# A change to a kernel

A Trainium2 kernel in raw Bass. Each change is traced through the code before it is run; then its result is given, and at the end why.

## The inputs

From the reference program:

~~~python
kernel_name = 'mk_decoder_postln_d1_seqx_r8_4365b9'
~~~

The reference program's inputs, by name, type and shape:

~~~text
x: float32 [8, 128, 128]
ctx_1024: float32 [8, 77, 128]
L0_attn_w_qkv: float32 [128, 3072]
L0_attn_w_conv: float32 [16, 1, 13, 1]
L0_attn_w_fc: float32 [1024, 128]
L0_attn_b_fc: float32 [128]
L0_ffn_gate_w: float32 [128, 8]
L0_ffn_w1: float32 [8, 128, 512]
L0_ffn_b1: float32 [8, 512]
L0_ffn_w2: float32 [8, 512, 128]
L0_ffn_b2: float32 [8, 128]
~~~

## The kernel

This version passes the check below. Parts that the changes do not touch are left out, as marked.

~~~python
from contextlib import ExitStack
import concourse.bass as bass
from concourse import mybir
F32 = mybir.dt.float32
U32 = mybir.dt.uint32
ALU = mybir.AluOpType
ACT = mybir.ActivationFunctionType
AX_X = mybir.AxisListType.X
P = 128
B, N, D = 8, 128, 128
H, DH = 16, 64
M = 32
L = N // M
ITERS = 6
K = 13
S = 77
E, F = 8, 512
FK = F // P
# ... lines 19 to 24 stand in the diff
PV_BANKS = (1, 2, 5)
QM_BANKS = (6, 7, 0)
CT_BANKS = (7, 0, 3, 4)
NB = B * N // P + E - 1
EPS = 1e-5
BANK = 512
QKL_BANKS = (6, 7, 0, 1, 4, 5, 6, 7)
WT_BANKS = (4, 5, 0, 1, 6, 7)
GG_VECTOR = (5, 7, 9, 11, 13, 15)
U_VECTOR = (0, 2)
U_SCALAR = (1, 3, 4, 5, 6, 7)
GG_SCALAR = tuple(h for h in range(H) if h not in GG_VECTOR)
ROW = D + 2
NS = 4
LOADS = ((NS, 6), (0, NS), (6, NB))
POWERS = NB - 2
# ... lines 41 to 55 left out
def program(nc, x, ctx_in, w_qkv, w_conv, w_fc, b_fc, gate_w, w1, b1, w2, b2, out):
    ctx = ExitStack()
    with ctx:
        def sb(name, shape, dtype=F32):
            return ctx.enter_context(nc.sbuf_tensor(name, shape, dtype))
        def sem(name):
            return ctx.enter_context(nc.semaphore(name))
        banks = ctx.enter_context(nc.psum_tensor("banks", [P, 8, BANK], F32))
        bank = [banks[:, i, :] for i in range(8)]
# ... lines 65 to 68 left out
        xT = sb("xT", [P, B * N])
        wqkv = sb("wqkv", [P, 3 * H * DH])
        WT = sb("WT", [P, 3, PAIRS, D])
        wfc = sb("wfc", [P, PAIRS, D])
        NV = sb("NV", [P, H, D])
        qkl = sb("qkl", [P, PAIRS, 2, B * M])
        GG = sb("GG", [P, B, 2, H, M])
        A1 = sb("A1", [P, B, H, M])
        E3 = sb("E3", [P, B, HG, N])
        E3T = sb("E3T", [P, 2, BANK])
        YT = sb("YT", [P, 2, BANK])
# ... lines 80 to 84 left out
        Tt = sb("Tt", [P, H, N])
        taps = sb("taps", [H, K])
        tapr = sb("tapr", [H, 2 * P - 1])
# ... lines 88 to 95 left out
        before = sb("before", [P, P])
# ... lines 97 to 99 left out
        block_no = sb("block_no", [1, NB])
        slot_u = sb("slot_u", [P, B], U32)
        expert_u = sb("expert_u", [1, NB], U32)
        number_u = sb("number_u", [P, NB], U32)
# ... lines 104 to 106 left out
        gg_flat = GG[:].rearrange("p b w h m -> p (b w h m)")
        b1T3 = b1T[:].rearrange("p (e k) -> p e k", e=E)
        U = gg_flat[:, 4096:8192].rearrange("p (b g d) -> p b g d", b=B, g=HG)
        CT = A1[:].rearrange("p b h m -> p (b h m)").rearrange("p (b g n) -> p b g n", b=B, g=HG)
        W = A2T
        xTr = GB[:].rearrange("p g m -> p (g m)").rearrange("p (b n) -> p b n", b=B)
        R = E3
        v_flat = V[:].rearrange("p g w m -> p (g w m)")
        gx = v_flat[0:S, 0:1024].rearrange("p (b n) -> p b n", b=B)
        w2s = E3[:].rearrange("p b g n -> p (b g n)").rearrange("p (e k d) -> p e k d", e=E, k=FK)
# ... lines 117 to 125 left out
        chosen = [A1[:].rearrange("p b h m -> p (b h m)")[:, BANK * n:BANK * n + NS * P] for n in range(2, 8)]
        chosen += [YT[:, n, 0:NS * P] for n in range(2)]
        qk_flat = qkl[:].rearrange("p a w c -> p (a w c)")
        xs = WT[:].rearrange("p w a d -> p (w a d)")[:, 0:NB * ROW].rearrange("p (j c) -> p j c", j=NB)
        xsT = qk_flat[:, 0:NB * P].rearrange("p (j t) -> p j t", j=NB)
        ys = qk_flat[:, NB * P:2 * NB * P].rearrange("p (j d) -> p j d", j=NB)
# ... lines 132 to 137 left out
        in_wfc, in_ctx, in_taps, in_bfc = sem("in_wfc"), sem("in_ctx"), sem("in_taps"), sem("in_bfc")
        in_ffn, in_b1, taps_out, in_T = sem("in_ffn"), sem("in_b1"), sem("taps_out"), sem("in_T")
        zero_done, ident_ready, const_ready = sem("zero_done"), sem("ident_ready"), sem("const_ready")
        taps_zero, taps_rev, taps_ready, xb_ready = (sem("taps_zero"), sem("taps_rev"), sem("taps_ready"),
                                                     sem("xb_ready"))
        ve, ac = sem("vector_step"), sem("scalar_step")
        xT_mm, xT_ready, xl_ready = sem("xT_mm"), sem("xT_ready"), sem("xl_ready")
        xTr_ready = sem("xTr_ready")
        qkl_mm, qkl_even, qkl_odd = sem("qkl_mm"), sem("qkl_even"), sem("qkl_odd")
        sim2_mm, sim2_shift, sim2_exp = sem("sim2_mm"), sem("sim2_shift"), sem("sim2_exp")
        A2_ready, A2T_ready = sem("A2_ready"), sem("A2T_ready")
        WT_mm, WT_ready = sem("WT_mm"), sem("WT_ready")
        GG_mm, GG_scalar, GG_vector = sem("GG_mm"), sem("GG_scalar"), sem("GG_vector")
        peak_ready, peak_mm, cinv_ready, c_mm, c_ready = (sem("peak_ready"), sem("peak_mm"), sem("cinv_ready"),
                                                          sem("c_mm"), sem("c_ready"))
# ... lines 153 to 162 stand in the diff
        GB_ready = sem("GB_ready")
        PV_mm, MM_ready, QM_mm, V_ready = sem("PV_mm"), sem("MM_ready"), sem("QM_mm"), sem("V_ready")
        Q_ready = [sem(f"Q_ready{n}") for n in range(RING)]
        U_mm, U_vector, U_scalar = sem("U_mm"), sem("U_vector"), sem("U_scalar")
        attn_mm, var_ready, std_ready, x1_ready = sem("attn_mm"), sem("var_ready"), sem("std_ready"), sem("x1_ready")
        x1T_mm, x1T_ready, cs_mm, gx_ready, xa_mm = (sem("x1T_mm"), sem("x1T_ready"), sem("cs_mm"), sem("gx_ready"),
                                                     sem("xa_mm"))
        x2_ready, res_ready, gsum_ready, gwc_ready = sem("x2_ready"), sem("res_ready"), sem("gsum_ready"), sem("gwc_ready")
        ctxg_mm, ctxe_ready, nmr_ready = sem("ctxg_mm"), sem("ctxe_ready"), sem("nmr_ready")
        gate_scaled, gate_exp, weight_ready = sem("gate_scaled"), sem("gate_exp"), sem("weight_ready")
        counting_ready, slot_no_ready, chosen_ready, sorted_mm = (sem("counting_ready"), sem("slot_no_ready"),
                                                                  sem("chosen_ready"), sem("sorted_mm"))
        in_gate, pos_ready, number_ready = sem("in_gate"), sem("pos_ready"), sem("number_ready")
# ... lines 176 to 178 left out
        slot_ready, expert_ready, carry_ready = sem("slot_ready"), sem("expert_ready"), sem("carry_ready")
        xs_zero, xs_cleared, xs_sent = sem("xs_zero"), sem("xs_cleared"), sem("xs_sent")
        xs_loaded = [sem(f"xs_loaded{n}") for n in range(len(LOADS))]
        xsT_mm, xsT_ready = sem("xsT_mm"), sem("xsT_ready")
        xsT_early = [sem("xsT_early0"), sem("xsT_early1")]
        up_mm, h_ready, down_mm, ys_ready = sem("up_mm"), sem("h_ready"), sem("down_mm"), sem("ys_ready")
        down_read, slot_var, slot_rstd, slot_std, rows_sent = (sem("down_read"), sem("slot_var"), sem("slot_rstd"),
                                                               sem("slot_std"), sem("rows_sent"))
        w1_in = [sem(f"w1_in{n}") for n in range(W1_SLOTS)]
        b2_in = [sem(f"b2_in{n}") for n in range(B2_SLOTS)]
        padded = nc.dram_tensor("padded_taps", (H, 2 * P - 1), F32)
        xs_dram = nc.dram_tensor("sorted_tokens", (NB * P, ROW), F32)
        toeplitz = bass.AP(padded, 0, [[1, P], [2 * P - 1, H], [1, N]])
# ... lines 192 to 199 stand in the diff
                        ("nb0", E), ("nb", E), ("start", E), ("base", E), ("cum", 2 * E), ("room", E), ("move", E),
                        ("carry", (1 + HB) * E), ("over", HB * E),
                        ("slots", HB * E), ("slot", B), ("bexp", NB)):
            cols[name] = (at, n)
            at += n
        assert at <= 1440
        def stat(name, lo=0, n=None):
            a, k = cols[name]
            return st[:, a + lo:a + lo + (k if n is None else n)]
        steps = ITERS * CH
        def ring(k):
            return slice(GC * (k % RING), GC * (k % RING) + GC)
        def expert_numbers(engine, lo, hi):
# ... lines 213 to 223 left out
        def GG_stored(h):
            if h in GG_VECTOR:
                return GG_vector, GG_VECTOR.index(h) + 1
            return GG_scalar, GG_SCALAR.index(h) + 1
# ... lines 228 to 231 left out
        def _(sp):
# ... lines 233 to 239 left out
            sp.dma_start(bfc, b_fc.rearrange("(a d) -> a d", a=1).broadcast_to([P, D])).then_inc(in_bfc, 16)
# ... lines 241 to 254 left out
            def second_bias(j):
                if j >= B2_SLOTS:
                    sp.wait_ge(down_read, j - B2_SLOTS + 1)
                sp.dma_start(b2b[:, j % B2_SLOTS, :], b2.rearrange("(a e) d -> a e d", a=1).broadcast_to([P, E, D])[:, experts[j], :]
# ... lines 259 to 275 left out
            for j in range(EARLY + 2, NB):
# ... lines 277 to 279 left out
            sp.wait_ge(rows_sent, 16 * NB)
        @block.gpsimd
        def _(pool):
# ... lines 283 to 298 left out
            for j in range(NB):
                nc.gpsimd.memset(block_no[:, j:j + 1], float(P * j)).then_inc(route_const, 1)
            pool.wait_ge(route_const, 3 + NB)
# ... lines 302 to 310 left out
            nc.gpsimd.tensor_scalar(tapr[:, P - 1:P], tapr[:, P - 1:P], 1.0, None, ALU.add).then_inc(taps_ready, 1)
            pool.wait_ge(ident_ready, 1)
            for q in range(4):
                eye = ident[quad(q), quad(q)]
                nc.gpsimd.tensor_scalar(eye_a[quad(q), :], eye, ONE_S, None, ALU.mult).then_inc(const_ready, 1)
            pool.wait_ge(const_ready, 1 + E + 4)
            nc.gpsimd.tensor_copy(res[:, 0:D], ident[:]).then_inc(res_ready, 1)
            nc.gpsimd.memset(res[:, DE - 1:DE], 1.0 / D).then_inc(res_ready, 1)
            pool.wait_ge(xT_ready, 2)
            nc.gpsimd.tensor_copy(xTr, xT[:].rearrange("p (b n) -> p b n", b=B)[:, :, ::-1]).then_inc(xTr_ready, 1)
            pool.wait_ge(in_bfc, 16)
            nc.gpsimd.tensor_tensor(xb[:], x_sb[:], bfc.unsqueeze(1).broadcast_to([P, B, D]), ALU.add
                                    ).then_inc(xb_ready, 1)
            pool.wait_ge(c_ready, 1)
# ... lines 325 to 336 stand in the diff
                    pool.wait_ge(V_ready, k + 1)
                else:
                    pool.wait_ge(V_ready, 2 * (k // 2 + 1))
                if k >= RING:
                    pool.wait_ge(MM_ready, k - RING + 2)
# ... lines 342 to 347 stand in the diff
            for n in range(NS):
                nc.gpsimd.tensor_scalar(slot_no[:, P * n:P * n + P], counting[:], float(P * n), None, ALU.add
                                        ).then_inc(slot_no_ready, 1)
            pool.wait_ge(pos_ready, 1)
            for b in range(B):
                nc.gpsimd.tensor_scalar(x2e[:, b, D + 1:ROW], stat("pos"), float(N * b) - NO_ROW, None, ALU.add
                                        ).then_inc(number_ready, 1)
            pool.wait_ge(minus_half, 1)
            def deviation(n):
                lo = HB * (n % 2)
                pool.wait_ge(var_ready, n + 1)
                nc.gpsimd.tensor_tensor(stat("rstd", lo, HB), stat("sd", lo, HB), stat("mhalf").broadcast_to([P, HB]),
                                        ALU.pow).then_inc(std_ready, 1)
            def sort_rows(n, lo, hi):
# ... lines 362 to 376 left out
            def slot_deviation(j):
                pool.wait_ge(slot_var, j + 1)
                nc.gpsimd.tensor_tensor(stat("rstd", j, 1), stat("sd", j, 1), stat("mhalf"), ALU.pow
                                        ).then_inc(slot_rstd, 1)
            slot_deviation(0)
            for j in range(NB):
# ... lines 383 to 386 left out
                nc.gpsimd.indirect_dma_start(out=out.rearrange("b n d -> (b n) d"),
                                             out_offset=bass.IndirectOffsetOnAxis(number_u[:, j:j + 1], 0),
                                             in_=ys[:, j, :], in_offset=None, bounds_check=B * N - 1,
                                             oob_is_err=False).then_inc(rows_sent, 16)
        @block.tensor
        def _(pe):
# ... lines 393 to 421 left out
            def sim2(hg):
                pe.wait_ge(qkl_even, hg + 1)
                pe.wait_ge(qkl_odd, hg + 1)
                for b in range(B):
                    for h in range(4 * hg, 4 * hg + 4):
                        k = slice(DH * (h % 2), DH * (h % 2) + DH)
                        c = ((b % 4) * HG + hg) * M
                        i = mm(bank[2 + b // 4][quad(h % 4), c:c + M], qkl[k, h // 2, 0, M * b:M * b + M],
                               qkl[k, h // 2, 1, M * b:M * b + M], start=True, stop=True)
                    if hg == HG - 1 and b % 4 == 3:
# ... lines 432 to 440 left out
            sim2(HG - 1)
# ... lines 442 to 445 left out
            for h in range(H):
# ... lines 447 to 452 left out
                k = slice(DH * (h % 2), DH * (h % 2) + DH)
# ... lines 454 to 461 left out
            def scale():
                pe.wait_ge(const_ready, 1)
                pe.wait_ge(cinv_ready, 1)
                mm(bank[3][:, 256:257], ones[:], stat("cinv")[0:1, :], start=True, stop=True).then_inc(c_mm, 1)
            def head_values(n, first, second):
                for p in range(4 * n, 4 * n + 4):
                    for w in range(2):
                        k = slice(DH * w, DH * w + DH)
# ... lines 470 to 477 left out
            def small_transposes():
# ... lines 479 to 481 left out
                pe.wait_ge(route_const, 3 + NB + E)
# ... lines 483 to 491 left out
            def first_of(k, n, q):
                g = GC * (k % RING) + n
                return mm(bank[PV_BANKS[k % RING]][quad(q), 64 * n:64 * n + 64], V[quad(q), g, 0, :], V[quad(q), g],
                          start=True, stop=True)
            def second_of(k, n, q):
                g = GC * (k % RING) + n
                return mm(bank[QM_BANKS[k % RING]][quad((q + 2) % 4), 64 * n:64 * n + 64], Q[quad(q), g, :],
# ... lines 499 to 515 left out
            def convolution(b):
                for h in range(H):
                    i = mm(bank[CT_BANKS[b % 4]][quad(h % 4), N * (h // 4):N * (h // 4) + N], A1[:, b, h, :], Tt[:, h, :],
# ... lines 519 to 527 left out
            pe.wait_ge(GG_scalar, len(GG_SCALAR))
            pe.wait_ge(GG_vector, len(GG_VECTOR))
            pe.wait_ge(xTr_ready, 1)
            for s in range(B + 5):
                if s < B:
                    if s >= 2:
                        pe.wait_ge(sim1_shift, s - 1)
                    mm(bank[1 + s % 2][:], xTr[:, s, :], GG[:, s, 0].rearrange("p h m -> p (h m)"),
                       start=True, stop=True).then_inc(sim1_mm, 1)
                    if s == 0:
                        peaks()
                    if s >= 2:
                        pe.wait_ge(exp3_done, HG * (s - 1))
                    for g in range(HG):
                        i = mm(bank[5 + s % 2][:, N * g:N * g + N], GG[:, s, 1, 4 * g:4 * g + 4].rearrange("p h m -> p (h m)"),
                               xT[:, N * s:N * s + N], start=True, stop=True)
                    i.then_inc(sim3_mm, 1)
                if s == 0:
                    scale()
                    pe.wait_ge(NV_ready, 1)
                    pe.wait_ge(in_b1, 16)
                    small_transposes()
                if s == 1:
                    pe.wait_ge(A2T_ready, 1)
                    pe.wait_ge(c_ready, 2)
                    squares(0)
                if s == 2:
                    pe.wait_ge(ctxT_ready, 1)
                    head_values(1, 0, 4)
                if s == 3:
                    pe.wait_ge(NV_ready, 2)
                    squares(1)
# ... lines 560 to 566 stand in the diff
                        i = tr(bank[7][:, P * g:P * g + P], E3[:, b, g, :], ident[:])
                    i.then_inc(E3T_mm, 1)
                if 4 <= s < B + 4:
                    b = s - 4
                    pe.wait_ge(E3T_ready, b + 1)
                    if b >= 1:
                        pe.wait_ge(YT_ready, b)
                    mm(bank[0][:], x_sb[:, b, :], E3T[:, b % 2, :], start=True, stop=True).then_inc(YT_mm, 1)
                if s >= 5:
                    b = s - 5
                    pe.wait_ge(YT_ready, b + 1)
                    if b < 2:
                        pe.wait_ge(V_ready, 2 * (b + 1))
                    if b >= 2:
                        pe.wait_ge(R_ready, b - 1)
                    for h in range(H):
# ... lines 583 to 585 left out
                if s == B + 1:
                    pe.wait_ge(sim1_shift, B)
# ... lines 588 to 593 left out
            pe.wait_ge(exp3_done, HG * B)
            pe.wait_ge(in_T, 16)
            for b in range(B):
                pe.wait_ge(A1_ready, b + 1)
                if b in (2, 3):
                    pe.wait_ge(R_ready, B + b - 3)
# ... lines 600 to 603 left out
            with pe.Fori(0, steps // RING):
                for i in range(RING):
# ... lines 606 to 610 left out
            def values(b):
                if b == 3:
                    pe.wait_ge(CT_ready, B)
                if b >= 4:
                    pe.wait_ge(*U_stored(b - 4))
                for g in range(HG):
                    for q in range(4):
                        i = mm(bank[b % 4][quad(q), D * g:D * g + D], W[quad(q), HG * b + g, :],
                               R[quad(q), b, g, :], start=True, stop=True)
                i.then_inc(U_mm, 1)
            def attention_output(b):
                pe.wait_ge(*U_stored(b))
                for g in range(HG):
                    i = mm(bank[4 + b // 4][:, D * (b % 4):D * (b % 4) + D], CT[:, b, g, :], U[:, b, g, :],
                           start=(g == 0), stop=(g == HG - 1))
                if b % 4 == 3:
# ... lines 627 to 633 stand in the diff
                attention_output(b)
            for b in halves[1]:
                values(b)
            attention_output(4)
            attention_output(5)
            def transposed(src, ready, n, done):
                for b in halves[n]:
                    pe.wait_ge(ready, b + 1)
                    i = tr(bank[n][:, N * (b % 4):N * (b % 4) + N], src[:, b, :], ident[:])
                i.then_inc(done, 1)
            def context_scores(n):
                pe.wait_ge(x1T_ready, n + 1)
                for b in halves[n]:
                    i = mm(bank[2 + n][0:S, N * (b % 4):N * (b % 4) + N], ctxT[:, b, :], xTn[:, N * b:N * b + N],
# ... lines 648 to 656 left out
            def residual(n, lo=0, hi=HB):
                for b in halves[n][lo:hi]:
                    mm(xa_of(b), xTn[:, N * b:N * b + N], res[:], start=(b % 2 == 0), stop=False)
# ... lines 660 to 666 left out
            def earlier_half():
                for b in range(HB):
                    mm(bank[1][:, 0:width], ones_pp[:],
                       stat("gm0", (HB + b) * E, E).unsqueeze(1).broadcast_to([P, 1 + HB, E]), start=(b == 0), stop=False)
# ... lines 671 to 727 left out
            for s in range(NB + 2):
                if NS <= s < NB:
                    tokens_transposed(s)
                    down(s - 2)
                if s < NB:
# ... lines 733 to 745 left out
                if NS <= s and len(experts) < NB:
                    experts += expert_numbers(mybir.EngineType.PE, len(experts), len(experts) + 1)
                if 2 <= s < NS or s >= NB:
                    down(s - 2)
        @block.scalar
        def _(act):
            for i in range(2):
                act.wait_ge(xl_ready, i + 1)
                nc.scalar.copy(xT[:, BANK * i:BANK * (i + 1)], bank[i][:]).then_inc(xT_ready, 1)
            def weights_transposed(n):
                act.wait_ge(WT_mm, n + 1)
                nc.scalar.copy(WT[:, n // 2, 4 * (n % 2):4 * (n % 2) + 4, :],
                               bank[WT_BANKS[n]][:].rearrange("p (a d) -> p a d", a=4)).then_inc(WT_ready, 1)
            weights_transposed(0)
            weights_transposed(1)
            for p in range(1, PAIRS, 2):
                act.wait_ge(qkl_mm, p + 1)
                nc.scalar.copy(qkl[:, p], bank[QKL_BANKS[p]][:].rearrange("p (w c) -> p w c", w=2)).then_inc(qkl_odd, 1)
            for n in range(2, 6):
                weights_transposed(n)
                if n in (4, 5):
                    i = n - 4
                    act.wait_ge(sim2_shift, i + 1)
                    nc.scalar.activation(A2[:, 16 * i:16 * i + 16], A2[:, 16 * i:16 * i + 16], ACT.Exp,
# ... lines 770 to 777 stand in the diff
                               ).then_inc(ac, 1)
                nc.scalar.copy(NV[:, 8 * n + 1:8 * n + 8:2, :], bank[second][:].rearrange("p (a d) -> p a d", a=4)
                               ).then_inc(NV_ready, 1)
            def contexts(n):
                act.wait_ge(ctxT_mm, n + 1)
                nc.scalar.copy(ctxT[:, 4 * n:4 * n + 4, :],
                               bank[7 * n][:, 0:4 * S].rearrange("p (a s) -> p a s", a=4)).then_inc(ctxT_ready, 1)
            def small_transposes():
                contexts(1)
                nc.scalar.copy(counting[:], bank[7][:, BANK - P:BANK]).then_inc(counting_ready, 1)
                nc.scalar.mul(gwc, bank[7][:, BANK - P - E:BANK - P], -1.0 / D).then_inc(gsum_ready, 1)
                nc.scalar.copy(b1T[:], bank[7][:, 4 * S:4 * S + E * FK]).then_inc(b1T_ready, 1)
            def first_P(n):
                act.wait_ge(P0_mm, n + 1)
                act.wait_ge(c_ready, 2)
                nc.scalar.activation(V[:, 16 * n:16 * n + 16, 0, :],
                                     bank[3 + n][:].rearrange("p (g m) -> p g m", g=16),
                                     ACT.Copy, scale=stat("cs0")).then_inc(V_ready, 2)
            head_values(0, 4, 7)
# ... lines 797 to 812 stand in the diff
                    first_P(0)
                    head_values(1, 0, 4)
                if s == 3:
                    first_P(1)
                if s >= 5:
                    b = s - 5
                    act.wait_ge(R_mm, b + 1)
                    nc.scalar.copy(R[:, b], bank[3 + b % 2][:].rearrange("p (g d) -> p g d", g=HG)).then_inc(R_ready, 1)
            for b in range(B):
                act.wait_ge(CT_mm, b + 1)
                nc.scalar.copy(CT[:, b], bank[CT_BANKS[b % 4]][:].rearrange("p (g n) -> p g n", g=HG)).then_inc(CT_ready, 1)
            for k in range(steps):
                act.wait_ge(QM_mm, k + 1)
                ps = bank[QM_BANKS[k % RING]][:].rearrange("p (g w m) -> p g w m", g=GC, w=2)
                if k >= steps - CH:
                    c = k % CH
                    nc.scalar.mul(W[:, GC * c:GC * c + GC, :], ps[:, :, 1, :], STEP_S).then_inc(V_ready, 1)
                else:
                    act.wait_ge(MM_ready, k + 2)
                    act.wait_ge(GB_ready, k + 2)
                    nc.scalar.mul(V[:, ring(k + CH)], ps, STEP_S).then_inc(V_ready, 1)
            def values(b):
                act.wait_ge(U_mm, b + 1)
                nc.scalar.copy(U[:, b], bank[b % 4][:].rearrange("p (g d) -> p g d", g=HG)).then_inc(U_scalar, 1)
            def transposed(n, done, ready):
                act.wait_ge(done, n + 1)
                nc.scalar.copy(xTn[:, BANK * n:BANK * n + BANK], bank[n][:]).then_inc(ready, 1)
# ... lines 840 to 848 left out
            def second_norm(n):
                for b in range(HB * n, HB * n + HB):
                    nc.scalar.activation(x2[:, b, :], xa_of(b)[:, 0:D], ACT.Identity, bias=stat("nmr", b, 1),
                                         scale=stat("rstd", b, 1)).then_inc(x2_ready, 1)
            def gate_weights(n):
                act.wait_ge(gate_scaled, n + 1)
                gs = stat("gs", HB * E * n, HB * E)
                nc.scalar.activation(gs, gs, ACT.Exp).then_inc(gate_exp, 1)
# ... lines 857 to 859 left out
            nc.scalar.copy(ctxe[:, :, D:DE], bank[0][0:S, 0:B * (E + 1)].rearrange("p (b e) -> p b e", b=B)
# ... lines 861 to 863 left out
            nc.scalar.preload_act_table(ACT.Exp)
            def squares():
                act.wait_ge(gates_read, 2)
                nc.scalar.mul(stat("nm").rearrange("p (k b) -> p k b", k=2), xa(1)[:, :, :, DE - 1], -1.0).then_inc(ac, 1)
                act.wait_ge(ac, 3)
                for b in range(HB, B):
                    i = nc.scalar.activation(x2[:, b, :], xa_of(b)[:, 0:D], ACT.Square, bias=stat("nm", b - HB, 1),
                                             accum_out=stat("sd", b, 1))
# ... lines 872 to 882 left out
            def tokens_transposed(j):
                act.wait_ge(xsT_mm, j - NS + 1)
                nc.scalar.copy(xsT[:, j, :], bank[6 + j % 2][:, 0:P]).then_inc(xsT_ready, 1)
            act.wait_ge(sorted_mm, 1)
            nc.scalar.copy(xsT[:, 0:2, :], bank[2][:, 0:2 * P].rearrange("p (j t) -> p j t", j=2)).then_inc(xsT_early[0], 1)
            for j in range(NB):
                if NS < j + 1 < NB:
# ... lines 890 to 893 left out
                for k in range(FK):
                    nc.scalar.activation(hT[:, j % 3, P * k:P * k + P], bank[j % 3][:, P * k:P * k + P], ACT.Gelu,
                                         bias=b1T3[:, experts[j], k:k + 1]).then_inc(h_ready, 1)
# ... lines 897 to 900 left out
                if 1 <= j and len(experts) < NB:
                    experts += expert_numbers(mybir.EngineType.Activation, len(experts), len(experts) + 1)
            nc.scalar.preload_act_table(ACT.Sqrt)
            for j in range(POWERS, NB):
                act.wait_ge(slot_var, j + 1)
                nc.scalar.activation(stat("sd", j, 1), stat("sd", j, 1), ACT.Sqrt).then_inc(slot_std, 1)
        @block.vector
        def _(dve):
            v = nc.vector
            count = [0]
            def step(ins):
                ins.then_inc(ve, 1)
                count[0] += 1
            def settle():
                dve.wait_ge(ve, count[0])
            for i in range(2):
                dve.wait_ge(xT_mm, i + 1)
                v.tensor_reduce(xl[:, P * i:P * i + P], bank[i][:].rearrange("p (c l) -> p c l", l=L), AX_X, ALU.add
# ... lines 919 to 922 left out
            for i in range(2):
                g = slice(16 * i, 16 * i + 16)
                ps = bank[2 + i][:].rearrange("p (g m) -> p g m", g=16)
                dve.wait_ge(sim2_mm, i + 1)
                step(v.tensor_reduce(stat("mx2", 16 * i, 16), ps, AX_X, ALU.max))
                settle()
                v.tensor_tensor(A2[:, g], ps, stat("mx2", 16 * i, 16).unsqueeze(2).broadcast_to([P, 16, M]),
                                ALU.subtract).then_inc(sim2_shift, 1)
            for i in range(2):
                g = slice(16 * i, 16 * i + 16)
                dve.wait_ge(sim2_exp, i + 1)
                step(v.tensor_reduce(stat("rs2", 16 * i, 16), A2[:, g], AX_X, ALU.add))
                settle()
                step(v.reciprocal(stat("rs2", 16 * i, 16), stat("rs2", 16 * i, 16)))
                settle()
                v.tensor_tensor(A2[:, g], A2[:, g], stat("rs2", 16 * i, 16).unsqueeze(2).broadcast_to([P, 16, M]),
# ... lines 939 to 947 stand in the diff
            v.transpose(A2T[:].rearrange("p g m -> p (g m)"), A2[:].rearrange("p g m -> p (g m)")).then_inc(A2T_ready, 1)
            for h in (9, 11, 13, 15):
                GG_copy(h)
            step(v.tensor_reduce(stat("cs"), A2[:], AX_X, ALU.add))
            dve.wait_ge(A2T_ready, 1)
            step(v.tensor_reduce(stat("rows"), A2T[:], AX_X, ALU.add))
            settle()
            step(v.tensor_reduce(stat("peak", 0, 1), stat("cs"), AX_X, ALU.max))
            v.tensor_reduce(stat("peak", 1, 1), stat("rows"), AX_X, ALU.max).then_inc(peak_ready, 1)
            dve.wait_ge(peak_mm, 1)
            step(v.tensor_reduce(stat("pk")[0:1, :], bank[3][0:1, 0:256].rearrange("p (w n) -> p w n", w=2),
                                 AX_X, ALU.max))
            settle()
            step(v.tensor_tensor(stat("prod")[0:1, :], stat("pk", 0, 1)[0:1, :], stat("pk", 1, 1)[0:1, :], ALU.mult))
            settle()
            v.reciprocal(stat("cinv")[0:1, :], stat("prod")[0:1, :]).then_inc(cinv_ready, 1)
            for s in range(B + 3):
                if s == 1:
                    dve.wait_ge(gsum_ready, 1)
                    dve.wait_ge(in_gate, 16)
                    v.tensor_tensor(gwc, gwc, gw[:], ALU.add).then_inc(gwc_ready, 1)
                if s < B:
                    ps = bank[1 + s % 2][:].rearrange("p (h m) -> p h m", h=H)
# ... lines 971 to 983 stand in the diff
                    v.tensor_scalar(stat("cs0"), bank[3][:, 256:257], 1.0 / QB, None, ALU.mult).then_inc(c_ready, 1)
                if 3 <= s:
                    b = s - 3
                    dve.wait_ge(E3T_mm, b + 1)
                    if b >= 2:
                        dve.wait_ge(YT_mm, b - 1)
                    v.tensor_copy(E3T[:, b % 2, :], bank[7][:]).then_inc(E3T_ready, 1)
# ... lines 991 to 1001 stand in the diff
            v.tensor_scalar(stat("pos"), stat("pos"), -1.0, float(N - 1), ALU.mult, ALU.add).then_inc(pos_ready, 1)
            dve.wait_ge(const_ready, 1 + E + 4)
            for k in range(steps):
                g = ring(k)
                if k >= CH:
                    dve.wait_ge(V_ready, k + 1)
                else:
                    dve.wait_ge(V_ready, 2 * (k // 2 + 1))
                    dve.wait_ge(W0_ready, k // 2 + 1)
                dve.wait_ge(PV_mm, k + 1)
                if k >= RING:
                    dve.wait_ge(QM_mm, k - RING + 1)
                pv = bank[PV_BANKS[k % RING]]
                v.scalar_tensor_tensor(out=MM[:, g].rearrange("p g w m -> p (g w m)"),
                                       in0=V[:, g].rearrange("p g w m -> p (g w m)"), scalar=ROOT_S,
                                       in1=pv[:], op0=ALU.mult, op1=ALU.subtract).then_inc(MM_ready, 1)
                if k == 0:
# ... lines 1019 to 1023 left out
                    step(v.tensor_copy(V[:, ring(RING)], V[:, GC * RING:GC * RING + GC]))
# ... lines 1025 to 1028 left out
                v.tensor_tensor(Q[:, g, :], GB[:, g], pv[:].rearrange("p (g w m) -> p g w m", g=GC, w=2)[:, :, 0, :],
                                ALU.add).then_inc(Q_ready[k % RING], 1)
            for b in U_VECTOR:
                dve.wait_ge(U_mm, b + 1)
                v.tensor_copy(U[:, b], bank[b % 4][:].rearrange("p (g d) -> p g d", g=HG)).then_inc(U_vector, 1)
            def variance(n, rows):
                lo = HB * (n % 2)
                for b in range(lo, lo + HB):
                    step(v.bn_stats(stat("bn", 6 * b, 6), rows(b)))
                settle()
                for b in range(lo, lo + HB):
                    step(v.bn_aggr(stat("mv", 2 * b, 2), stat("bn", 6 * b, 6)))
                settle()
                v.tensor_scalar(stat("sd", lo, HB), mean_var(lo)[:, :, 1], EPS, None, ALU.add).then_inc(var_ready, 1)
            def mean_var(lo):
                return stat("mv", 2 * lo, 2 * HB).rearrange("p (b w) -> p b w", w=2)
            def first_norm(n):
                lo = HB * n
                dve.wait_ge(attn_mm, n + 1)
                step(v.tensor_tensor(y[:, lo:lo + HB, :], xb[:, lo:lo + HB, :],
                                     bank[4 + n][:].rearrange("p (b d) -> p b d", b=HB), ALU.add))
# ... lines 1050 to 1052 left out
                for b in range(lo, lo + HB):
                    v.tensor_scalar(x1[:, b, :], y[:, b, :], stat("mv", 2 * b, 1), stat("rstd", b, 1),
                                    ALU.subtract, ALU.mult).then_inc(x1_ready, 1)
# ... lines 1056 to 1060 left out
            def select(n):
# ... lines 1062 to 1064 left out
                step(v.tensor_reduce(half("gmx", n).rearrange("p (k b) -> p k b", k=2), z, AX_X, ALU.max))
                settle()
                v.tensor_tensor(half("gp", n, E).rearrange("p (k b e) -> p k b e", k=2, b=2), z,
                                half("gmx", n).rearrange("p (k b) -> p k b", k=2).unsqueeze(3).broadcast_to(pairs),
# ... lines 1069 to 1071 left out
                step(v.scalar_tensor_tensor(out=gm, in0=grid(half("gp", n, E)), scalar=0.0,
                                            in1=prio[:].unsqueeze(1).broadcast_to(he), op0=ALU.is_ge, op1=ALU.mult))
                settle()
                step(v.tensor_reduce(half("gsm", n), gm, AX_X, ALU.max))
                settle()
                v.tensor_tensor(gm, gm, half("gsm", n).unsqueeze(2).broadcast_to(he), ALU.is_equal
# ... lines 1078 to 1080 left out
            def squares_scaled():
                dve.wait_ge(squares_ready, HB)
                v.tensor_scalar(half("sd", 1), half("sd", 1), 1.0 / D, EPS, ALU.mult, ALU.add).then_inc(var_ready, 1)
            def shift_and_scale(n):
                dve.wait_ge(std_ready, 3 + n)
                v.tensor_tensor(grid(half("gs", n, E)), grid(half("gp", n, E)),
                                half("rstd", n).unsqueeze(2).broadcast_to(he), ALU.mult).then_inc(gate_scaled, 1)
                if n == 0:
                    v.scalar_tensor_tensor(out=half("nmr", 0), in0=mean_var(0)[:, :, 0], scalar=-1.0,
                                           in1=half("rstd", 0), op0=ALU.mult, op1=ALU.mult).then_inc(nmr_ready, 1)
                else:
                    v.tensor_tensor(half("nmr", 1), stat("nm"), half("rstd", 1), ALU.mult).then_inc(nmr_ready, 1)
            def token_weights(n):
                dve.wait_ge(gate_exp, n + 1)
                step(v.tensor_reduce(half("grs", n), grid(half("gs", n, E)), AX_X, ALU.add))
                settle()
                v.reciprocal(x2e[:, HB * n:HB * n + HB, D], half("grs", n)).then_inc(weight_ready, 1)
            ee = [P, E, E]
            tri = grid(stat("tri"))
            def blocks_needed(n, out):
                step(v.tensor_scalar(stat(out), bank[n][:, HB * E:HB * E + E], (P - 1) / 2, ROUND, ALU.add, ALU.add))
                settle()
                step(v.scalar_tensor_tensor(out=tri, in0=stat(out).unsqueeze(1).broadcast_to(ee), scalar=-ROUND,
                                            in1=below[:], op0=ALU.add, op1=ALU.mult))
                settle()
            def slots_of(n):
                slots = grid(stat("slots"))
                settle()
                step(v.tensor_tensor(slots, slots, grid(stat(f"gm{n}", HB * E, HB * E)), ALU.mult))
                settle()
                step(v.tensor_reduce(half("slot", n), slots, AX_X, ALU.add))
                settle()
                v.tensor_copy(slot_u[:, HB * n:HB * n + HB], half("slot", n)).then_inc(slot_ready, 1)
            def first_slots():
                dve.wait_ge(rank_mm, 1)
                blocks_needed(0, "nb0")
                step(v.tensor_reduce(stat("start"), tri, AX_X, ALU.add))
                settle()
                step(v.tensor_tensor(grid(stat("slots")), stat("start").unsqueeze(1).broadcast_to(he),
                                     grid(bank[0][:, 0:HB * E]), ALU.add))
                v.tensor_copy(grid(stat("carry", 0, HB * E))[0:1], stat("start")[0:1, :].unsqueeze(1).broadcast_to([1, HB, E])
# ... lines 1122 to 1125 left out
                step(v.scalar_tensor_tensor(out=stat("cum", 0, E), in0=stat("nb0"), scalar=-ROUND, in1=stat("start"),
                                            op0=ALU.add, op1=ALU.add))
                settle()
                step(v.tensor_scalar(stat("room"), stat("cum", 0, E), -1.0, stat("cum", E - 1, 1), ALU.mult, ALU.add))
                settle()
                step(v.tensor_tensor(stat("base"), stat("room"), stat("start"), ALU.subtract))
            def second_slots():
# ... lines 1133 to 1135 left out
                step(v.tensor_tensor(over, rank, stat("cum", 0, E).unsqueeze(1).broadcast_to(he), ALU.is_ge))
                blocks_needed(1, "nb")
                step(v.tensor_reduce(stat("move"), tri, AX_X, ALU.add))
                settle()
                step(v.tensor_tensor(stat("start"), stat("move"), stat("base"), ALU.add))
                settle()
                step(v.tensor_tensor(over, over, stat("start").unsqueeze(1).broadcast_to(he), ALU.mult))
                settle()
                step(v.tensor_tensor(grid(stat("slots")), over, rank, ALU.add))
                shift_and_scale(1)
                slots_of(1)
            def first_experts():
                held = stat("mx1", 0, EARLY * E)[0:1, :].rearrange("p (j e) -> p j e", j=EARLY)
                settle()
                step(v.tensor_tensor(held, stat("cum", 0, E)[0:1, :].unsqueeze(1).broadcast_to([1, EARLY, E]),
                                     block_no[:, 0:EARLY].unsqueeze(2).broadcast_to([1, EARLY, E]), ALU.is_le))
                settle()
                step(v.tensor_reduce(stat("bexp", 0, EARLY)[0:1, :], held, AX_X, ALU.add))
# ... lines 1154 to 1156 left out
            def other_experts():
                n = NB - EARLY
                held = stat("mx1", 0, n * 2 * E)[0:1, :].rearrange("p (j e) -> p j e", j=n)
                first, second = stat("cum", 0, E)[0:1, :], stat("cum", E, E)[0:1, :]
                bexp = stat("bexp", EARLY, n)[0:1, :]
                step(v.scalar_tensor_tensor(out=second, in0=stat("nb")[0:1, :], scalar=-ROUND, in1=stat("move")[0:1, :],
                                            op0=ALU.add, op1=ALU.add))
                settle()
                step(v.tensor_tensor(second, second, stat("room")[0:1, :], ALU.add))
                settle()
                step(v.tensor_tensor(held, stat("cum")[0:1, :].unsqueeze(1).broadcast_to([1, n, 2 * E]),
                                     block_no[:, EARLY:].unsqueeze(2).broadcast_to([1, n, 2 * E]), ALU.is_le))
                settle()
                step(v.tensor_reduce(bexp, held, AX_X, ALU.add))
                settle()
                step(v.scalar_tensor_tensor(out=bexp, in0=held[:, :, E - 1], scalar=-float(E), in1=bexp,
                                            op0=ALU.mult, op1=ALU.add))
# ... lines 1174 to 1178 left out
            dve.wait_ge(xb_ready, 1)
# ... lines 1180 to 1182 left out
            dve.wait_ge(route_const, 3 + NB + E)
# ... lines 1184 to 1196 left out
            def with_bias(j):
# ... lines 1198 to 1201 left out
                v.tensor_tensor(yt[:, j % 4, :], bank[4 + j % 2][:, 0:D], b2b[:, j % B2_SLOTS, :], ALU.add
                                ).then_inc(down_read, 1)
            def numbers_taken(lo, hi):
                v.tensor_scalar(number_u[:, lo:hi], xs[:, lo:hi, D + 1], NO_ROW, None, ALU.add).then_inc(number_ready, 1)
# ... lines 1206 to 1208 left out
            def weighted(j):
                row = yt[:, j % 4, :]
                step(v.scalar_tensor_tensor(out=row, in0=row, scalar=xs[:, j, D:D + 1], in1=xs[:, j, 0:D],
                                            op0=ALU.mult, op1=ALU.add))
            def spread(j):
                step(v.bn_stats(stat("bn", 6 * j, 6), yt[:, j % 4, :]))
                settle()
                step(v.bn_aggr(stat("mv", 2 * j, 2), stat("bn", 6 * j, 6)))
                settle()
                v.tensor_scalar(stat("sd", j, 1), stat("mv", 2 * j + 1, 1), EPS, None, ALU.add).then_inc(slot_var, 1)
            def normed(j):
                if j < POWERS:
                    dve.wait_ge(slot_rstd, j + 1)
                else:
                    dve.wait_ge(slot_std, j - POWERS + 1)
                    step(v.reciprocal(stat("rstd", j, 1), stat("sd", j, 1)))
                    settle()
                v.tensor_scalar(ys[:, j, :], yt[:, j % 4, :], stat("mv", 2 * j, 1), stat("rstd", j, 1),
                                ALU.subtract, ALU.mult).then_inc(ys_ready, 1)
# ... lines 1228 to 1230 left out
            for j in range(NB):
# ... lines 1232 to 1243 left out
                if j < NB - 1:
# ... lines 1245 to 1247 left out
            spread(NB - 1)
            normed(NB - 1)
INS = ["x", "ctx_1024", "L0_attn_w_qkv", "L0_attn_w_conv", "L0_attn_w_fc", "L0_attn_b_fc", "L0_ffn_gate_w",
       "L0_ffn_w1", "L0_ffn_b1", "L0_ffn_w2", "L0_ffn_b2"]
def kernel(**inputs):
# ... lines 1253 to 1261 left out
    args.append(nc.dram_tensor("out_x", (B, N, D), F32, kind="ExternalOutput").ap())
# ... lines 1263 to 1265 left out
~~~

## The check

Each version is built for the chip and then run in the instruction-level simulator with its race detector on. The run must end, and the outputs must be finite and agree with the reference within bounds. A version can fail by a data race, a semaphore race, a deadlock, NaN or inf, wrong values, a read of memory that it has not written, or a refusal by the build. The simulator fills memory that was never written with NaN and refuses most reads of bytes that still belong to an earlier tile. The race detector takes semaphore waits and drains, with what follows from them, as order. Queue order serves between TensorE's matmuls and transposes, except in the row-tile case below; on another engine it does not order a compute instruction's write after an earlier compute instruction's read, whatever the distance. It also counts as data races, when nothing orders them, two engines on one PSUM bank and 32-partition quadrant, reads included; two matmuls from different row tiles of one tiling mode into one bank and quadrant; and two Pool instructions in which different Q7 cores both read or both write the same 16 partitions, the cores being counted from each operand's start partition. A wait on an engine's compute instruction covers its earlier compute instructions. Most reads of SBUF or PSUM bytes last written under another tensor's name are refused, padding included.

## Change 1, to the kernel above

~~~diff
--- before.py
+++ after.py
@@ -19,6 +19,7 @@
 PAIRS = H // 2
 HG = H // 4
 GROUPS = B * HG
+SIM_SCALE = DH ** -0.5 / L
 CH = 4
 GC = GROUPS // CH
 RING = 3
@@ -153,10 +154,10 @@
         P0_mm, W0_ready = sem("P0_mm"), sem("W0_ready")
         ctxT_mm, ctxT_ready, b1T_ready = sem("ctxT_mm"), sem("ctxT_ready"), sem("b1T_ready")
         NV_mm, NV_ready = sem("NV_mm"), sem("NV_ready")
-        sim1_mm, sim1_shift, exp1_done, rsum1, A1_ready = (sem("sim1_mm"), sem("sim1_shift"), sem("exp1_done"),
-                                                           sem("rsum1"), sem("A1_ready"))
-        sim3_mm, max3_ready, exp3_done, rsum3, attn3_ready = (sem("sim3_mm"), sem("max3_ready"), sem("exp3_done"),
-                                                              sem("rsum3"), sem("attn3_ready"))
+        sim1_mm, sim1_shift, exp1_done, sums_read, A1_ready = (sem("sim1_mm"), sem("sim1_shift"), sem("exp1_done"),
+                                                           sem("sums_read"), sem("A1_ready"))
+        sim3_mm, max3_ready, exp3_done, R_scaled = (sem("sim3_mm"), sem("max3_ready"), sem("exp3_done"),
+                                                  sem("R_scaled"))
         E3T_mm, E3T_ready, YT_mm, YT_ready = sem("E3T_mm"), sem("E3T_ready"), sem("YT_mm"), sem("YT_ready")
         R_mm, R_ready = sem("R_mm"), sem("R_ready")
         CT_mm, CT_ready = sem("CT_mm"), sem("CT_ready")
@@ -192,8 +193,8 @@
         cols = {}
         at = 0
         for name, n in (("mx2", GROUPS), ("rs2", GROUPS), ("cs", GROUPS), ("rows", GROUPS), ("peak", 2), ("pk", 2),
-                        ("prod", 1), ("cinv", 1), ("c", 1), ("cs0", 1), ("mx1", B * H), ("rs1", B * H), ("nm3", B * HG),
-                        ("s3", B * HG), ("r3", B * HG), ("bn", 6 * NB), ("mv", 2 * NB), ("sd", NB), ("rstd", NB),
+                        ("prod", 1), ("cinv", 1), ("c", 1), ("cs0", 1), ("mx1", B * H), ("sm", B * (HG + H)), ("nm3", B * HG),
+                        ("bn", 6 * NB), ("mv", 2 * NB), ("sd", NB), ("rstd", NB),
                         ("mhalf", 1), ("pos", 1),
                         ("gmx", B), ("nm", HB), ("grs", B), ("gp", B * E), ("gs", B * E), ("nmr", B), ("gsm", B),
                         ("gm0", (1 + 2 * HB) * E), ("gm1", (1 + 2 * HB) * E), ("tri", E * E),
@@ -325,12 +326,13 @@
             for n in range(2):
                 nc.gpsimd.tensor_scalar(V[:, 16 * n:16 * n + 16, 1, :], A2[:, 16 * n:16 * n + 16], stat("c"), None,
                                         ALU.mult).then_inc(W0_ready, 1)
+            def scaled_R(b):
+                pool.wait_ge(R_ready, b + 1)
+                nc.gpsimd.tensor_tensor(R[:, b], R[:, b], stat("sm", (HG + H) * b, HG).unsqueeze(2)
+                                        .broadcast_to([P, HG, N]), ALU.mult).then_inc(R_scaled, 1)
             for b in range(B):
-                pool.wait_ge(rsum3, b + 1)
-                nc.gpsimd.tensor_tensor(E3[:, b], E3[:, b], stat("r3", HG * b, HG).unsqueeze(2)
-                                        .broadcast_to([P, HG, N]), ALU.mult).then_inc(attn3_ready, 1)
-                pool.wait_ge(rsum1, b + 1)
-                nc.gpsimd.tensor_tensor(A1[:, b], A1[:, b], stat("rs1", H * b, H).unsqueeze(2)
+                pool.wait_ge(sums_read, b + 1)
+                nc.gpsimd.tensor_tensor(A1[:, b], A1[:, b], stat("sm", (HG + H) * b + HG, H).unsqueeze(2)
                                         .broadcast_to([P, H, M]), ALU.mult).then_inc(A1_ready, 1)
             for k in range(steps):
                 if k >= CH:
@@ -342,6 +344,9 @@
                 P_part = V[:, GC * k:GC * k + GC, 0, :] if k < CH else V[:, ring(k), 0, :]
                 nc.gpsimd.tensor_tensor(GB[:, ring(k)], P_part, eye_a[:].unsqueeze(1).broadcast_to([P, GC, M]), ALU.add
                                         ).then_inc(GB_ready, 1)
+                if k == RING - 1:
+                    for b in range(B):
+                        scaled_R(b)
             pool.wait_ge(QM_mm, steps)
             nc.gpsimd.memset(xs, 0.0).then_inc(xs_zero, 1)
             pool.wait_ge(counting_ready, 1)
@@ -560,7 +565,7 @@
                     pe.wait_ge(b1T_ready, 1)
                 if 3 <= s < B + 3:
                     b = s - 3
-                    pe.wait_ge(attn3_ready, b + 1)
+                    pe.wait_ge(exp3_done, HG * (b + 1))
                     if b >= 1:
                         pe.wait_ge(E3T_ready, b)
                     for g in range(HG):
@@ -627,7 +632,7 @@
                     i.then_inc(attn_mm, 1)
             halves = (range(0, B // 2), range(B // 2, B))
             pe.wait_ge(V_ready, steps + CH)
-            pe.wait_ge(R_ready, B)
+            pe.wait_ge(R_scaled, B)
             for b in halves[0]:
                 values(b)
             for b in halves[0]:
@@ -770,8 +775,9 @@
                                          scale=DH ** -0.5 / L / L).then_inc(sim2_exp, 1)
             for h in GG_SCALAR:
                 act.wait_ge(GG_mm, h + 1)
-                nc.scalar.copy(GG[:, :, :, h, :].rearrange("p b w m -> p w b m"),
-                bank[(4 + h) % 8][:].rearrange("p (w b m) -> p w b m", w=2, b=B)).then_inc(GG_scalar, 1)
+                nc.scalar.mul(GG[:, :, :, h, :].rearrange("p b w m -> p w b m"),
+                              bank[(4 + h) % 8][:].rearrange("p (w b m) -> p w b m", w=2, b=B), SIM_SCALE
+                              ).then_inc(GG_scalar, 1)
             def head_values(n, first, second):
                 act.wait_ge(NV_mm, n + 1)
                 nc.scalar.copy(NV[:, 8 * n:8 * n + 8:2, :], bank[first][:].rearrange("p (a d) -> p a d", a=4)
@@ -797,16 +803,18 @@
             contexts(0)
             for s in range(B + 5):
                 if 4 <= s < B + 4:
+                    if s == 5:
+                        act.wait_ge(xb_ready, 1)
                     act.wait_ge(YT_mm, s - 3)
                     nc.scalar.copy(YT[:, (s - 4) % 2, :], bank[0][:]).then_inc(YT_ready, 1)
                 if s < B:
                     act.wait_ge(sim1_shift, s + 1)
-                    nc.scalar.activation(A1[:, s], A1[:, s], ACT.Exp, scale=DH ** -0.5 / L).then_inc(exp1_done, 1)
+                    nc.scalar.activation(A1[:, s], A1[:, s], ACT.Exp).then_inc(exp1_done, 1)
                     act.wait_ge(max3_ready, s + 1)
                     for g in range(HG):
                         nc.scalar.activation(E3[:, s, g, :], bank[5 + s % 2][:, N * g:N * g + N], ACT.Exp,
-                                             bias=stat("nm3", HG * s + g, 1), scale=DH ** -0.5 / L,
-                                             accum_out=stat("s3", HG * s + g, 1)).then_inc(exp3_done, 1)
+                                             bias=stat("nm3", HG * s + g, 1),
+                                             accum_out=stat("sm", (HG + H) * s + g, 1)).then_inc(exp3_done, 1)
                 if s == 0:
                     small_transposes()
                 if s == 1:
@@ -939,9 +947,9 @@
                                 ALU.mult).then_inc(A2_ready, 1)
             def GG_copy(h):
                 dve.wait_ge(GG_mm, h + 1)
-                v.tensor_copy(GG[:, :, :, h, :].rearrange("p b w m -> p w b m"),
-                              bank[(4 + h) % 8][:].rearrange("p (w b m) -> p w b m", w=2, b=B)
-                              ).then_inc(GG_vector, 1)
+                v.tensor_scalar(GG[:, :, :, h, :].rearrange("p b w m -> p w b m"),
+                                bank[(4 + h) % 8][:].rearrange("p (w b m) -> p w b m", w=2, b=B), SIM_SCALE, None,
+                                ALU.mult).then_inc(GG_vector, 1)
             GG_copy(5)
             GG_copy(7)
             dve.wait_ge(A2_ready, 2)
@@ -971,13 +979,11 @@
                     dve.wait_ge(sim1_mm, s + 1)
                     step(v.tensor_reduce(stat("mx1", H * s, H), ps, AX_X, ALU.max))
                     dve.wait_ge(sim3_mm, s + 1)
-                    step(v.tensor_reduce(stat("nm3", HG * s, HG),
-                                         bank[5 + s % 2][:].rearrange("p (g n) -> p g n", g=HG), AX_X, ALU.max))
+                    v.tensor_reduce(stat("nm3", HG * s, HG), bank[5 + s % 2][:].rearrange("p (g n) -> p g n", g=HG),
+                                    AX_X, ALU.max, negate=True).then_inc(max3_ready, 1)
                     settle()
                     v.tensor_tensor(A1[:, s], ps, stat("mx1", H * s, H).unsqueeze(2).broadcast_to([P, H, M]),
                                     ALU.subtract).then_inc(sim1_shift, 1)
-                    v.tensor_scalar(stat("nm3", HG * s, HG), stat("nm3", HG * s, HG), -DH ** -0.5 / L, None,
-                                    ALU.mult).then_inc(max3_ready, 1)
                 if s == 0:
                     dve.wait_ge(c_mm, 1)
                     v.tensor_copy(stat("c"), bank[3][:, 256:257]).then_inc(c_ready, 1)
@@ -991,11 +997,10 @@
                 if 1 <= s < B + 1:
                     b = s - 1
                     dve.wait_ge(exp3_done, HG * (b + 1))
-                    v.reciprocal(stat("r3", HG * b, HG), stat("s3", HG * b, HG)).then_inc(rsum3, 1)
                     dve.wait_ge(exp1_done, b + 1)
-                    step(v.tensor_reduce(stat("rs1", H * b, H), A1[:, b], AX_X, ALU.add))
+                    step(v.tensor_reduce(stat("sm", (HG + H) * b + HG, H), A1[:, b], AX_X, ALU.add))
                     settle()
-                    v.reciprocal(stat("rs1", H * b, H), stat("rs1", H * b, H)).then_inc(rsum1, 1)
+                    v.reciprocal(stat("sm", (HG + H) * b, HG + H), stat("sm", (HG + H) * b, HG + H)).then_inc(sums_read, 1)
             dve.wait_ge(route_const, 3 + NB + 1)
             step(v.tensor_reduce(stat("pos"), before[:], AX_X, ALU.add))
             settle()
~~~

### Trace

1. Hunks in diff order.
 - `SIM_SCALE` constant added.
 - Semaphores `rsum1`, `rsum3`, `attn3_ready` removed; `sums_read`, `R_scaled` added.
 - Stat columns `rs1`, `s3`, `r3` replaced by `sm` of B*(HG+H).
 - Pool: the E3 scaling goes, A1 scaling waits `sums_read`, `scaled_R(b)` runs after k = 2.
 - PE: the transposes into bank 7 wait `exp3_done`; `values` waits `R_scaled`.
 - Scalar: GG copies multiply by SIM_SCALE; the exps drop scale; sums go to `sm`; new `xb_ready` wait at s = 5.
 - Vector: `GG_copy` scales; `nm3` comes from a negated max; one reciprocal covers 20 columns.

2. Scale algebra. Both GG halves are read by sim1 (`GG[:, s, 0]`) and sim3 (`GG[:, s, 1, ...]`), and all 16 heads go through GG_SCALAR or GG_VECTOR, both now scaled. The logits in banks 1/2 and 5/6 are therefore pre-scaled. sim1: max subtracted, exp without scale. sim3: exp(x + nm3) with nm3 = -max. Sim2 does not use GG and keeps its own scale. The values agree, provided `negate=True` negates the reduced maximum, which is what the name says.

3. Does deferring the row normalisation commute? E3[:, b, g, :] has rows (head in group, landmark) on partitions and tokens on the free axis. The accumulated sum is per (partition, g). The chain is transpose, x times E3T, then times NV, giving R[p, b, g, d] with the same p and g. Multiplying R by 1/sum[p, g] across 128 values of d equals normalising E3 first. `broadcast_to([P, HG, N])` has N = D = 128, so the shape matches. Unnormalised sums are at most 128 and at least 1, so there is no overflow or zero.

4. `sm` indexing. Trip b = 0: accumulators at 0..3, reduce into 4..19, reciprocal 0..19. b = 3: 60..63, 64..79, reciprocal 60..79. b = 7: 140..159, the end of 160. Pool reads 20b+4 for A1 and 20b for R. All 20 columns are written before the reciprocal: the vector queue waits `exp3_done` 4(b+1) and then does `settle()` on the reduce. The scalar engine's next accumulators use other columns.

5. Column total: old 128+32+32+32 = 224 for rs1, nm3, s3, r3; new 160+32 = 192. The assert on 1440 stays satisfied. Question: `held` views begin at `mx1` and may run past its 128 columns; do they hit live data? n*2*E is at most 15*16 = 240, inside 128+160. It can overlap `sm`, but those writes follow `attn_mm`, whose matmuls follow `R_scaled` 8, after the last Pool read of `sm`. The vector reciprocal that read `sm` is covered too, since Pool waited `sums_read` 8 before. Closed.

6. Vector max step. `mx1` is a counted step; `nm3` increments only `max3_ready`. `settle()` therefore waits for mx1, the only thing the subtraction needs. The scalar engine reads nm3 and bank 5+s%2 after `max3_ready` s+1. PE rewrites that bank after `exp3_done` 4(s-1): at s = 2 that is 4, meaning s = 0 fully read, and the vector read preceded it. No bank conflict.

7. Operand legality. The GG views have free dimensions w, b, m, three of them. Output strides are 512, 1024, 1; fp32, PSUM read and SBUF write. One tensor input with an immediate suits VectorE, and `nc.scalar.mul` is used elsewhere from PSUM. `scaled_R` on Pool reads R and `sm`, both SBUF, all partitions from 0, so each Q7 core keeps its own partitions. The Trainium skill's PSUM page forbids Pool only for PSUM operands, and none is here.

8. PE transposes. At s = 3, b = 0 the wait is `exp3_done` 4; at s = 10, b = 7 it is 32. Four increments per b in queue order make the counts exact. Bank 7 waits `E3T_ready` b. Before the first, `b1T_ready` covers the last small-transpose read by the scalar engine. R overwrites E3[:, b] after `R_mm` b+1, which follows the transposes of that b. Pool no longer touches E3 there.

9. Lost transitive orders. `attn3_ready` carried everything Pool had done before it. What needed that?
 - `bfc` is a view whose definition is left out; Pool reads it for `xb`. The new `act.wait_ge(xb_ready, 1)` at s = 5, before YT slot 1 is written, is consistent with it living there. Pool reaches `xb_ready` after `xT_ready` 2 and `in_bfc`, neither depending on s = 5, so there is no cycle.
 - xTr lives in GB. Pool's first GB write comes after `sums_read` 8, which follows `exp1_done` 8 and so sim1_mm 8. Closed.
 - Pool's `W0_ready` writes V[..., 1, :], and `first_of` reads both halves of V. Its first call lies in lines left out near `if s == B + 1`. The vector queue waits `W0_ready` explicitly, but PE's own wait is not printed. This cannot be settled from the shown lines and remains a risk.

10. Pool loop and deadlock. k = 0, 1, 2 emit GB_ready 1..3, then `scaled_R(0..7)` waits `R_ready` 1..8. R_ready comes from the scalar s loop, ahead of its CT and iteration loops. R_mm comes from the PE s loop and needs V_ready, YT_ready and NV_ready, none from Pool's k loop. The scalar engine at k = 2 needs GB_ready 4, after `scaled_R`; its R copies are already done. No cycle. A1 scaling still precedes, so the CT copies can advance.

11. R reads. `values` waits `R_scaled` 8, incremented once per b. R_scaled 8 implies R_ready 8, so banks 3 and 4 are also released. The other `R_ready` waits (b-1 and B+b-3) keep their original producer and counts. The later w2 weights in E3 replace R; their load wait is left out, but Pool's writes are ordered before `U_mm`.

12. A1. Vector reduces A1[:, b], settles, reciprocal increments `sums_read`; Pool then writes A1[:, b]; PE waits A1_ready b+1. CT[:, b] overwrites the same 512 columns only after CT_mm. Ordered.

13. Weighing. Arithmetic, columns, counts and the wait graph close. The riskiest new access is the in-place scaling of R, closed by `pool.wait_ge(R_ready, b + 1)` before it and `pe.wait_ge(R_scaled, B)` after it. The residual doubt is an order that only `attn3_ready` supplied, such as V's second half for PE; it would show as a data race. The forecast is a pass.

Verdict before the run: it passes the check (chance of passing: 82 in 100).

### Result

The version passed the check.

## Why change 1 passed

A near version failed with a data race:

~~~text
RaceCondition: Single-core race (core 0)
WRITE(YT) without proper synchronization with prior op READ(YT) which is Pool instruction #59, but this WRITE is only synchronized with Pool instructions through #58.
Prior Instruction I-454 :  PL TensorTensor wait:S[in_bfc]>=16 out=[dt.float32@xb_set:[[1024, 128], [1, 1024]]] in=[dt.float32@x_sb_set:[[1024, 128], [1, 1024]], dt.float32@YT_set+512:[[1024, 128], [0, 8], [1, 128]]] op=AluOpType.add  update:S[xb_ready]++1
Current Instruction I-2958 : ACT TensorCopy wait:S[YT_mm]>=2 out=[dt.float32@YT_set+512:[[1024, 128], [1, 512]]] in=[dt.float32@banks_set:[[4096, 128], [1, 512]]]  update:S[YT_ready]++1
~~~

From that version to this one:

~~~diff
--- before.py
+++ after.py
@@ -804,4 +804,6 @@
             for s in range(B + 5):
                 if 4 <= s < B + 4:
+                    if s == 5:
+                        act.wait_ge(xb_ready, 1)
                     act.wait_ge(YT_mm, s - 3)
                     nc.scalar.copy(YT[:, (s - 4) % 2, :], bank[0][:]).then_inc(YT_ready, 1)
~~~

The easiest place to break was YT slot 1. Pool computes `xb` from `bfc`, and the near version's message places that operand at `YT_set+512`, the slot that `nc.scalar.copy(YT[:, (s - 4) % 2, :], bank[0][:])` first writes at s = 5.

In the kernel before the change, PE waited `attn3_ready` before the transposes. Pool incremented it after the `xb` add, so the order reached the scalar engine through `E3T_mm`, `E3T_ready` and `YT_mm`. The change makes PE wait `exp3_done`, which carries nothing about that add.

The near version lacks only the two added lines. Its message names READ(YT) by I-454, Pool instruction #59, against WRITE by I-2958, ordered only through #58. That #58 is the `xTr` copy, known through `xTr_ready`, is likely. `act.wait_ge(xb_ready, 1)` restores the edge. Slot 0 at s = 4 does not overlap the bytes read, and the later slot 1 copies of this loop follow on the same queue after the wait.

The deciding rule, from the check's text and the message, is that a write needs a semaphore order after another engine's earlier read. The rest holds by `R_ready` before the scaling, `R_scaled` after it, and `sums_read` after both kinds of sum.

On a chip. No chip run of this version is shown, and a pass in the simulator leaves that open.

The trace in hindsight. The forecast was right. Step 9 decided it: it asked what else `attn3_ready` had carried and tied the new `xb_ready` wait to YT slot 1, which the near version's message confirms. Step 13 named the R scaling as the riskiest access instead; that is also closed by its two waits. 
Step 9 inferred the place of `bfc` from the new wait, since the line that defines it is left out. Its doubt about `W0_ready` and PE's read of V is settled for the simulator by the pass. Step 11 left the w2 load's wait unseen.

To carry over. When a wait on one engine's semaphore is replaced by a wait on another's, list every earlier read and write by the first engine that the old wait ordered, including reads of constants parked in a buffer that is reused later, and find a remaining wait for each.
